# A change to a kernel

A Trainium2 kernel in raw Bass. Each change is traced through the code before it is run; then its result is given, and at the end why.

## The inputs

From the reference program:

~~~python
kernel_name = 'mk_metaformer_d1_conv_nchw512_r4_11ce72'
~~~

The reference program's inputs, by name, type and shape:

~~~text
x: float32 [4, 128, 16, 16]
L0_conv_gamma: float32 [128]
L0_conv_beta: float32 [128]
L0_conv_Wqkv: float32 [384, 128]
L0_conv_bqkv: float32 [384]
L0_conv_Wproj: float32 [128, 128]
L0_conv_bproj: float32 [128]
L0_ffn_qidx: int32 [128, 128]
L0_ffn_scales: float32 [1024]
L0_ffn_W: float32 [128, 128]
~~~

## The kernel

This version passes the check below. Parts that the changes do not touch are left out, as marked.

~~~python
from contextlib import ExitStack
import concourse.bass as bass
from concourse import mybir
ALU = mybir.AluOpType
ACT = mybir.ActivationFunctionType
AX_X = mybir.AxisListType.X
F32 = mybir.dt.float32
I32 = mybir.dt.int32
NF4 = [-1.0, -0.6961928009986877, -0.5250730514526367, -0.39491748809814453, -0.28444138169288635,
       -0.18477343022823334, -0.09105003625154495, 0.0, 0.07958029955625534, 0.16093020141124725,
       0.24611230194568634, 0.33791524171829224, 0.44070982933044434, 0.5626170039176941,
       0.7229568362236023, 1.0]
NF4_BLOCK = 16
EPS_CHANNEL = 1e-6
EPS_ATTN = 1e-5
EPS_FFN = 1e-5
def metaformer_kernel(nc, x, gamma, beta, wqkv, bqkv, wproj, bproj, qidx, scales, wffn, out):
    B, C, HH, WW = x.shape
    T = HH * WW
    NH = 8
    D = C // NH
    P = 128
    NT = T // P
    GH = 4
    R = P // GH
    NG = NH // GH
    NGRP = B * NG
    NB = B * NH
    NJ = T // R
    NE = 12
    L = B - 1
    assert C == P and NT == 2 and D == 16 and T == 256 and R == 2 * D and B == 4
    MROW = (D, 0)
    x_v = x.rearrange("b c h w -> b c (h w)")
    out_v = out.rearrange("b c h w -> b c (h w)")
    col = lambda v: v.rearrange("(c a) -> c a", a=1)
    with ExitStack() as ctx:
        def sb(name, shape, dt=F32):
            return ctx.enter_context(nc.sbuf_tensor(name, shape, dt))
        def pb(name, shape):
            return ctx.enter_context(nc.psum_tensor(name, shape, F32))
        def sem(name):
            return ctx.enter_context(nc.semaphore(name))
        xs = sb("xs", [P, B, T])
        xb = sb("xb", [P, B, T])
        ident, cmat, avg = sb("ident", [P, P]), sb("cmat", [P, P]), sb("avg", [P, P])
        gcol, bcol, bpcol = sb("gcol", [P, 1]), sb("bcol", [P, 1]), sb("bpcol", [P, 1])
        braw, bsum = sb("braw", [P, 3]), sb("bsum", [P, 3])
        mask, ones = sb("mask", [P, NG]), sb("ones", [P, NG])
        bpv = sb("bpv", [P, 1])
        Q, K, V = range(3)
        bqk = sb("bqk", [P, 2, NG])
        wqkv_n = sb("wqkv_n", [P, 3, C])
        wproj_n, wffn_n = sb("wproj_n", [P, C]), sb("wffn_n", [P, C])
        wqk_t = sb("wqk_t", [P, 2, C])
        wv_t = sb("wv_t", [P, C])
# ... lines 57 to 67 left out
        qt = sb("qt", [P, B, NG, T])
# ... lines 69 to 81 left out
        S0, S1, S2, E0, E1, OB, MA, MB = (pb(n, [P, 2 * T]) for n in ("S0", "S1", "S2", "E0", "E1", "OB", "MA", "MB"))
        x_in = [sem(f"x_in{b}") for b in range(B)]
        wqk_in, wv_in, gamma_in, beta_in, braw_in, bv_in = (
            sem(n) for n in ("wqk_in", "wv_in", "gamma_in", "beta_in", "braw_in", "bv_in"))
        wproj_in, wffn_in, nf4_in, bproj_in = sem("wproj_in"), sem("wffn_in"), sem("nf4_in"), sem("bproj_in")
        avg_ok, fill_ok, ident_ok, cmat_ok, eps_ok = (sem(n) for n in ("avg_ok", "fill_ok", "ident_ok", "cmat_ok", "eps_ok"))
        vones_ok, mask_ok, bsum_ok, bv_ok, bqk_ok = (sem(n) for n in ("vones_ok", "mask_ok", "bsum_ok", "bv_ok", "bqk_ok"))
        pe_bb, pe_bv, pe_bpv, bpv_ok, xb_ok = (sem(n) for n in ("pe_bb", "pe_bv", "pe_bpv", "bpv_ok", "xb_ok"))
        nf4_step, lora_ok = sem("nf4_step"), sem("lora_ok")
        pe_w, pe_wv, wqk_ok, wv_ok, pe_w2, w2_ok, pe_wx, wx_ok = (
            sem(n) for n in ("pe_w", "pe_wv", "wqk_ok", "wv_ok", "pe_w2", "w2_ok", "pe_wx", "wx_ok"))
        pe_w2c, w2c_ok, pe_wl, wl_ok = (sem(n) for n in ("pe_w2c", "w2c_ok", "pe_wl", "wl_ok"))
        pe_c1, sq1_ok, pe_v1, ln1_ok, rs1_ok, tc_ok = (
            sem(n) for n in ("pe_c1", "sq1_ok", "pe_v1", "ln1_ok", "rs1_ok", "tc_ok"))
        pe_k, pe_q, k_ok, k1_ok, q_ok, pe_v, v_ok = (
            sem(n) for n in ("pe_k", "pe_q", "k_ok", "k1_ok", "q_ok", "pe_v", "v_ok"))
# ... lines 98 to 108 left out
        UNITS = (NB - 2 * GH) // 2
        FIRST_LATE = NB - 2 * GH
        def max_heads(u):
            return (2 * GH + 2 * u, 2 * GH + 2 * u + 1)
        def exp_heads(u):
            g, r = divmod(u, 2)
            return (GH * g + 2, GH * g + 3) if r == 0 else (GH * g, GH * g + 1)
        EXP_ORDER = [v for u in range(UNITS) for v in exp_heads(u)] + list(range(FIRST_LATE, NB))
        EXP_AT = {v: n for n, v in enumerate(EXP_ORDER)}
        def max_bank(v):
            return (S0, S1, S2, OB)[v % GH] if v < 2 * GH else (S0, S1, S2)[(v - 2 * GH) % 3]
        def max_before(v):
            return v - GH if v < 2 * GH + 3 else v - 3
        def exp_bank(n):
            return (E0, E1)[n % 2] if n < FIRST_LATE else (S0, E0, E1, S1, S2, S0, E0, E1)[n - FIRST_LATE]
        CENTER1, VAR1 = (None, None, None, 0), (None, None, None, 1)
        KQ, VAL = (None, None, 1, 3), (None, 2, 4, 9)
        DIVIDE, PROJ = (5, 8), (6, 9)
        CENTER2, VAR2, GATE = (7, 10), (8, 11), (8,)
        W2, W2C, WL = 5, 7, 11
        LATE_G, LATE_B = NGRP - 3, L - 1
        def av_at(u):
            g, r = divmod(u - 2, 2)
            return g if r == 0 and 0 <= g < LATE_G else None
        def due(units, u):
            return units.index(u) if u in units else None
        def front(b):
            return (E0, E1, E0, OB)[b]
        LA, LX, LG = (E0, S0), (S1, S2), (OB, E1)
        def x1_bank(b):
            return S1 if b == LATE_B else MB
        block = ctx.enter_context(nc.Block())
        @block.sync
        def _(sp):
            sp.dma_start(xs[:, 0, :], x_v[0]).then_inc(x_in[0], 16)
            w_v = wqkv.rearrange("(h p d) c -> p h d c", h=NH, p=3)
            for part in (K, Q):
                sp.dma_start(wqkv_n[:, part, :], w_v[part]).then_inc(wqk_in, 16)
            sp.dma_start(xs[:, 1, :], x_v[1]).then_inc(x_in[1], 16)
            sp.dma_start(wqkv_n[:, V, :], w_v[V]).then_inc(wv_in, 16)
            sp.dma_start(xs[:, 2, :], x_v[2]).then_inc(x_in[2], 16)
            sp.dma_start(wproj_n[:, :], wproj).then_inc(wproj_in, 16)
            sp.dma_start(wffn_n[:, :], wffn).then_inc(wffn_in, 16)
            sp.dma_start(qidx_i[:, :], qidx).then_inc(nf4_in, 16)
            sp.dma_start(scale_s[:, :], scales.rearrange("(o j) -> o j", o=P)).then_inc(nf4_in, 16)
            sp.dma_start(xs[:, 3, :], x_v[3]).then_inc(x_in[3], 16)
            with nc.allow_non_contiguous_dma(reason="the maxima, one element per partition, into rows"):
                for v in range(NB):
                    g, i = divmod(v, GH)
                    b, gi = divmod(g, NG)
                    row = R * i + MROW[gi]
                    sp.wait_ge(max_ok, v + 1)
                    sp.dma_start(qt[row:row + 1, b, gi, :], mx[:, v, :]).then_inc(m_in[g], 16)
            for b in range(L):
                sp.wait_ge(res_ok, b + 1)
                sp.dma_start(out_v[b], res[:, b, :]).then_inc(stored, 16)
            for t in range(NT):
                sp.wait_ge(last_res, t + 1)
                sp.dma_start(out_v[L][:, t * P:(t + 1) * P], res[:, L, t * P:(t + 1) * P]).then_inc(stored, 16)
            sp.wait_ge(stored, 16 * (L + NT))
        @block.gpsimd
        def _(pool):
            pool.wait_ge(fill_ok, 1)
            pool.affine_select(out=cmat[:, :], in_=cmat[:, :], compare_op=ALU.not_equal, fill=1.0 - 1.0 / C, base=0,
                               pattern=[[-1, P]], channel_multiplier=1).then_inc(cmat_ok, 1)
            pool.wait_ge(fill_ok, 2)
            pool.affine_select(out=ident[:, :], in_=ident[:, :], compare_op=ALU.not_equal, fill=1.0, base=0,
                               pattern=[[-1, P]], channel_multiplier=1).then_inc(ident_ok, 1)
            with nc.allow_non_contiguous_dma(reason="small vectors, one element per partition"):
                pool.dma_start(braw[:, V:V + 1], bqkv.rearrange("(h p d a) -> p h d a", h=NH, p=3, a=1)[V]).then_inc(bv_in, 16)
                pool.dma_start(bpcol[:, :], col(bproj)).then_inc(bproj_in, 16)
            pool.memset(vp[:, :, :, :, D:R].rearrange("p b t h r -> p (b t h) r"), 1.0).then_inc(vones_ok, 1)
            pool.wait_ge(nf4_in, 32)
            pool.tensor_copy(qidx_f[:, :], qidx_i[:, :]).then_inc(nf4_step, 1)
            pool.wait_ge(nf4_step, 1)
            for k, value in enumerate(NF4):
                pool.tensor_scalar(pick[:, k, :], qidx_f[:, :], float(k), value, ALU.is_equal, ALU.mult).then_inc(nf4_step, 1)
            pool.wait_ge(bpv_ok, 1)
            for b in range(B):
                pool.wait_ge(x_in[b], 16)
                pool.tensor_scalar(xb[:, b, :], xs[:, b, :], bpv[:, 0:1], None, ALU.add).then_inc(xb_ok, 1)
            n, half = 1 + len(NF4), len(NF4) // 2
            while half:
                pool.wait_ge(nf4_step, n)
                pool.tensor_tensor(pick[:, 0:half, :], pick[:, 0:half, :], pick[:, half:2 * half, :], ALU.add).then_inc(nf4_step, 1)
                n, half = n + 1, half // 2
            pool.wait_ge(nf4_step, n)
            pool.tensor_tensor(lora_s[:, :, :], pick[:, 0, :].rearrange("o (j k) -> o j k", k=NF4_BLOCK),
                               scale_s[:, :].unsqueeze(2).to_broadcast([P, C // NF4_BLOCK, NF4_BLOCK]),
                               ALU.mult).then_inc(lora_ok, 1)
            for b in range(L):
                pool.wait_ge(fr_ok, b + 1)
                pool.tensor_tensor(res[:, b, :], fr[:, b, :], x1c[:, b, :], ALU.add).then_inc(res_ok, 1)
        @block.scalar
        def _(act):
            act.preload_act_table_set("natural_log_exp_and_others")
            with nc.allow_non_contiguous_dma(reason="small vectors, one element per partition"):
                b_v = bqkv.rearrange("(h p d a) -> p h d a", h=NH, p=3, a=1)
                act.dma_start(bcol[:, :], col(beta)).then_inc(beta_in, 16)
                for part in (Q, K):
                    act.dma_start(braw[:, part:part + 1], b_v[part]).then_inc(braw_in, 16)
                act.dma_start(gcol[:, :], col(gamma)).then_inc(gamma_in, 16)
            act.wait_ge(eps_ok, 2)
            def square1(b):
                act.wait_ge(pe_c1, b + 1)
                act.activation(sq1[:, b, :], front(b)[:, 0:T], ACT.Square).then_inc(sq1_ok, 1)
            def rstd1(b):
                act.wait_ge(pe_v1, b + 1)
                act.activation(ln1v[:, b, :], front(b)[:, T:2 * T], ACT.Ln, bias=eps1[:, 0:1], scale=1.0 + EPS_ATTN).then_inc(ln1_ok, 1)
                act.wait_ge(ln1_ok, b + 1)
                act.activation(rs1[:, b, :], ln1v[:, b, :], ACT.Exp, scale=-0.5).then_inc(rs1_ok, 1)
            def keep_q(b):
                act.wait_ge(pe_q, b + 1)
                for gi in range(NG):
                    act.activation(qt[:, b, gi, :], MA[:, T:2 * T], ACT.Identity, bias=bqk[:, Q, gi:gi + 1],
                                   scale=mask[:, gi:gi + 1]).then_inc(q_ok, 1)
            def keep_k1():
                act.wait_ge(pe_k, 2)
                for gi in range(NG):
                    act.activation(kt[:, 1, gi, :], MB[:, 0:T], ACT.Identity, bias=bqk[:, K, gi:gi + 1],
                                   scale=mask[:, gi:gi + 1]).then_inc(k1_ok, 1)
            def keep_v(b):
                act.wait_ge(pe_v, b + 1)
                if b == 0:
                    act.wait_ge(vones_ok, 1)
                act.activation(vp[:, b, :, :, 0:D].rearrange("p t h d -> p (t h) d"),
                               MA[:, 0:T].rearrange("p (x d) -> p x d", d=D), ACT.Copy).then_inc(v_ok, 1)
            def exponential(v):
                n = EXP_AT[v]
                act.wait_ge(pe_s, n + 1)
                if v >= NE:
                    act.wait_ge(pe_av, (v - NE) // GH + 1)
                act.activation(ex[:, v % NE, :, :].rearrange("p t q -> p (t q)"), exp_bank(n)[:, :], ACT.Exp,
                               scale=float(D) ** -0.5).then_inc(ex_ok, 1)
            def square2(b):
                act.wait_ge(pe_c2, b + 1)
                act.activation(sq2[:, b, :], MA[:, 0:T], ACT.Square).then_inc(sq2_ok, 1)
            def rstd2(b):
                act.wait_ge(pe_v2, b + 1)
                act.activation(ln2v[:, b, :], MA[:, T:2 * T], ACT.Ln, bias=eps2[:, 0:1]).then_inc(ln2_ok, 1)
                act.wait_ge(ln2_ok, b + 1)
                act.activation(rs2[:, b, :], ln2v[:, b, :], ACT.Exp, scale=-0.5).then_inc(rs2_ok, 1)
            square1(0)
            rstd1(0)
            square1(1)
            act.wait_ge(bqk_ok, 2)
            keep_q(0)
            rstd1(1)
            square1(2)
            rstd1(2)
            keep_q(1)
            keep_k1()
            keep_v(0)
            act.wait_ge(pe_wx, 1)
            act.activation(wx_t[:, :, :].rearrange("c a o -> c (a o)"), E1[:, 0:T], ACT.Copy).then_inc(wx_ok, 1)
            for u in range(UNITS):
                for v in exp_heads(u):
                    exponential(v)
                if u == 0:
                    act.wait_ge(pe_bpv, 1)
                    act.wait_ge(bproj_in, 16)
                    act.activation(bpv[:, :], MA[:, 0:1], ACT.Identity, bias=bpcol[:, 0:1]).then_inc(bpv_ok, 1)
                b = due(VAL, u)
                if b is not None:
                    keep_v(b)
                b = due(CENTER1, u)
                if b is not None:
                    square1(b)
# ... lines 277 to 282 left out
                b = due(CENTER2, u)
                if b is not None:
                    square2(b)
                b = due(VAR2, u)
                if b is not None:
                    rstd2(b)
            for v in range(FIRST_LATE, NB):
                exponential(v)
            rstd2(2)
            def last_square(t):
                act.wait_ge(last_c2, t + 1)
                act.activation(sq2[:, L, t * P:(t + 1) * P], LX[t][:, 0:P], ACT.Square).then_inc(last_sq, 1)
            def last_log(t):
                act.wait_ge(last_v2, t + 1)
                act.activation(ln2v[:, L, t * P:(t + 1) * P], LX[t][:, T:T + P], ACT.Ln, bias=eps2[:, 0:1]).then_inc(last_ln, 1)
            def last_rstd(t):
                act.wait_ge(last_ln, t + 1)
                act.activation(rs2[:, L, t * P:(t + 1) * P], ln2v[:, L, t * P:(t + 1) * P], ACT.Exp, scale=-0.5).then_inc(last_rs, 1)
# ... lines 301 to 307 left out
        def _(dve):
            dve.memset(avg[:, :], 1.0 / C).then_inc(avg_ok, 1)
            dve.memset(cmat[:, :], -1.0 / C).then_inc(fill_ok, 1)
            dve.memset(ident[:, :], 0.0).then_inc(fill_ok, 1)
            dve.memset(eps1[:, :], EPS_ATTN * EPS_CHANNEL).then_inc(eps_ok, 1)
            dve.memset(eps2[:, :], EPS_FFN).then_inc(eps_ok, 1)
            dve.wait_ge(ident_ok, 1)
            dve.tensor_reduce(mask[:, :], ident[:, :].rearrange("p (i g d) -> p g i d", i=GH, g=NG), mybir.AxisListType.XY,
                              ALU.add).then_inc(mask_ok, 1)
            for gi in range(NG):
                dve.tensor_reduce(ones[:, gi:gi + 1], ident[:, MROW[gi]:P:R], AX_X, ALU.add).then_inc(mask_ok, 1)
            dve.wait_ge(pe_w, 1)
            dve.tensor_copy(wqk_t[:, :, :].rearrange("c a o -> c (a o)"), S2[:, 0:2 * C]).then_inc(wqk_ok, 1)
            def scale1(b):
                dve.wait_ge(rs1_ok, b + 1)
                if b == 0:
                    dve.wait_ge(gamma_in, 16)
                dve.scalar_tensor_tensor(tc[:, b, :], front(b)[:, 0:T], gcol[:, 0:1], rs1[:, b, :],
                                         ALU.mult, ALU.mult).then_inc(tc_ok, 1)
            def keep_k(b):
                dve.wait_ge(pe_k, b + 1)
                for gi in range(NG):
                    dve.tensor_scalar(kt[:, b, gi, :], MB[:, 0:T], mask[:, gi:gi + 1], bqk[:, K, gi:gi + 1],
                                      ALU.mult, ALU.add).then_inc(k_ok, 1)
            def maximum(v):
                dve.wait_ge(pe_max, v + 1)
                dve.tensor_reduce(mx[:, v, :], max_bank(v)[:, :].rearrange("p (t k) -> p t k", t=NT),
                                  AX_X, ALU.max, negate=True).then_inc(max_ok, 1)
            def turn_o(g):
                b, gi = divmod(g, NG)
                dve.wait_ge(pe_av, g + 1)
                dve.transpose(ob[:, b, gi, :, :].rearrange("p j e -> p (j e)"),
                              OB[:, gi * T:(gi + 1) * T]).then_inc(ob_ok, 1)
            def divide(b):
                dve.wait_ge(ob_ok, NG * (b + 1))
                dve.reciprocal(rden[:, b, :, :], ob[:, b, :, :, D].rearrange("p g j -> p j g")).then_inc(rden_ok, 1)
                dve.wait_ge(rden_ok, b + 1)
                dve.tensor_tensor(on[:, b, :, :, :], ob[:, b, :, :, 0:D].rearrange("p g j d -> p j g d"),
                                  rden[:, b, :, :].unsqueeze(3).to_broadcast([P, NJ, NG, D]), ALU.mult).then_inc(on_ok, 1)
                dve.wait_ge(on_ok, b + 1)
                dve.transpose(ot[:, b, :], on[:, b, :, :, :].rearrange("p j g d -> p (j g d)")).then_inc(ot_ok, 1)
            def keep_x1(b):
                dve.wait_ge(pe_x1, b + 1)
                dve.wait_ge(xb_ok, b + 1)
                dve.tensor_tensor(x1c[:, b, :], x1_bank(b)[:, 0:T], xb[:, b, :], ALU.add).then_inc(x1_ok, 1)
            def scale2(b):
                dve.wait_ge(pe_f, b + 1)
                dve.wait_ge(rs2_ok, b + 1)
                dve.tensor_tensor(fr[:, b, :], MB[:, T:2 * T], rs2[:, b, :], ALU.mult).then_inc(fr_ok, 1)
            dve.wait_ge(pe_bb, 1)
            dve.wait_ge(braw_in, 32)
            dve.tensor_tensor(bsum[:, 0:2], S1[:, 0:2], braw[:, 0:2], ALU.add).then_inc(bsum_ok, 1)
            dve.wait_ge(bsum_ok, 1)
            dve.wait_ge(mask_ok, 3)
            dve.tensor_scalar(bqk[:, Q, :], mask[:, :], bsum[:, Q:Q + 1], None, ALU.mult).then_inc(bqk_ok, 1)
            dve.scalar_tensor_tensor(bqk[:, K, :], mask[:, :], bsum[:, K:K + 1], ones[:, :], ALU.mult, ALU.add).then_inc(bqk_ok, 1)
            scale1(0)
            dve.wait_ge(pe_wv, 1)
            dve.tensor_copy(wv_t[:, :], S2[:, 2 * C:3 * C]).then_inc(wv_ok, 1)
            dve.wait_ge(bqk_ok, 2)
            keep_k(0)
            scale1(1)
            dve.wait_ge(pe_bv, 1)
            dve.wait_ge(bv_in, 16)
            dve.tensor_tensor(bsum[:, V:V + 1], MB[:, T:T + 1], braw[:, V:V + 1], ALU.add).then_inc(bv_ok, 1)
            for v in (0, 1):
                maximum(v)
            for v in (2, 3):
                maximum(v)
            scale1(2)
            for v in range(GH, 2 * GH):
                maximum(v)
            for u in range(UNITS):
                b = due(GATE, u - 1)
                if b is not None:
                    scale2(b)
                for v in max_heads(u):
                    maximum(v)
                b = due(KQ, u)
# ... lines 387 to 394 left out
                if u == W2:
                    dve.wait_ge(pe_w2, 1)
                    dve.tensor_copy(w2_t[:, :], OB[:, 0:C]).then_inc(w2_ok, 1)
                b = due(DIVIDE, u)
                if b is not None:
                    divide(b)
                b = due(PROJ, u)
                if b is not None:
                    keep_x1(b)
                if u == W2C:
                    dve.wait_ge(pe_w2c, 1)
                    dve.tensor_copy(w2c_t[:, :], OB[:, 0:C]).then_inc(w2c_ok, 1)
            dve.wait_ge(pe_wl, 1)
            dve.tensor_copy(wl_t[:, :, :].rearrange("c a o -> c (a o)"), OB[:, 0:T]).then_inc(wl_ok, 1)
            turn_o(LATE_G)
            divide(LATE_B)
# ... lines 411 to 413 left out
            dve.wait_ge(pe_c2, LATE_B + 1)
            dve.tensor_copy(cen[:, :], MA[:, 0:T]).then_inc(cen_ok, 1)
            dve.wait_ge(cen_ok, 1)
            dve.tensor_tensor(sq2[:, LATE_B, :], cen[:, :], cen[:, :], ALU.mult).then_inc(late_sq, 1)
            H = NJ // NT
            for t in range(NT):
# ... lines 420 to 432 left out
            for t in range(NT):
# ... lines 434 to 438 left out
                dve.tensor_tensor(fr[:, L, t * P:(t + 1) * P], LG[t][:, T:T + P], rs2[:, L, t * P:(t + 1) * P],
                                  ALU.mult).then_inc(last_fr, 1)
                dve.wait_ge(last_fr, t + 1)
                dve.wait_ge(last_x1c, t + 1)
                dve.tensor_tensor(res[:, L, t * P:(t + 1) * P], fr[:, L, t * P:(t + 1) * P], x1c[:, L, t * P:(t + 1) * P],
                                  ALU.add).then_inc(last_res, 1)
        @block.tensor
        def _(pe):
            free = {}
            def take(bank, sem_, value):
                if bank.name in free:
                    pe.wait_ge(*free[bank.name])
                free[bank.name] = (sem_, value)
            def turn(dst, src):
                return pe.transpose(dst, src, ident[:, :])
            def keep_warm(n):
                for _ in range(n):
                    pe.matmul(S0[:, 0:P // 2], avg[:, :], avg[:, 0:P // 2], start=True, stop=True)
            def center1(b):
                pe.wait_ge(x_in[b], 16)
                if b == L:
                    pe.wait_ge(max_ok, 2 * GH)
                take(front(b), tc_ok, b + 1)
                pe.matmul(front(b)[:, 0:T], cmat[:, :], xs[:, b, :], start=True, stop=True).then_inc(pe_c1, 1)
            def var1(b):
                pe.wait_ge(sq1_ok, b + 1)
                pe.matmul(front(b)[:, T:2 * T], avg[:, :], sq1[:, b, :], start=True, stop=True).then_inc(pe_v1, 1)
            def project_k(b):
                pe.wait_ge(tc_ok, b + 1)
                if b == 1:
                    take(MB, k1_ok, NG)
                else:
                    take(MB, k_ok, NG * max(b, 1))
                pe.matmul(MB[:, 0:T], wqk_t[:, K, :], tc[:, b, :], start=True, stop=True).then_inc(pe_k, 1)
            def project_q(b):
                pe.wait_ge(tc_ok, b + 1)
                take(MA, q_ok, NG * (b + 1))
                pe.matmul(MA[:, T:2 * T], wqk_t[:, Q, :], tc[:, b, :], start=True, stop=True).then_inc(pe_q, 1)
            def values_of(b):
                take(MA, v_ok, b + 1)
                for t in range(NT):
                    last = pe.matmul(MA[:, t * C:(t + 1) * C], tc[:, b, t * P:(t + 1) * P],
                                     wv_t[:, :], start=True, stop=True)
                last.then_inc(pe_v, 1)
            def score_max(v, t):
                g, i = divmod(v, GH)
                b, gi = divmod(g, NG)
                r, n = R * i, (D, R)[gi]
                if t == 0:
                    if v >= GH:
                        pe.wait_ge(max_ok, max_before(v) + 1)
                    if i == 0:
                        if b == 1:
                            pe.wait_ge(k1_ok, gi + 1)
                        else:
                            pe.wait_ge(k_ok, NG * max(b - 1, 0) + gi + 1)
                        pe.wait_ge(q_ok, g + 1)
                last = pe.matmul(max_bank(v)[:, t * T:(t + 1) * T], qt[r:r + n, b, gi, t:T:NT], kt[r:r + n, b, gi, :],
                                 start=True, stop=True)
                if t == NT - 1:
                    last.then_inc(pe_max, 1)
            def score_exp(v, t):
                g, i = divmod(v, GH)
                b, gi = divmod(g, NG)
                r, n = R * i, (D + 1, R)[gi]
                at = EXP_AT[v]
                if t == 0:
                    if at % GH == 0:
                        pe.wait_ge(m_in[g], 16 * GH)
                    if at == 0:
                        pe.wait_ge(tc_ok, 3)
                    elif at == 1:
                        pe.wait_ge(wx_ok, 1)
                    elif at < FIRST_LATE:
                        pe.wait_ge(ex_ok, at - 1)
                    elif at == FIRST_LATE:
                        pe.wait_ge(max_ok, NB - 2)
                    elif at < FIRST_LATE + 3:
                        pe.wait_ge(ex_ok, at - 2)
                    elif at < FIRST_LATE + 5:
                        pe.wait_ge(max_ok, NB + at - FIRST_LATE - 4)
                    else:
                        pe.wait_ge(ex_ok, at - 4)
                last = pe.matmul(exp_bank(at)[:, t * T:(t + 1) * T], kt[r:r + n, b, gi, t * P:(t + 1) * P],
                                 qt[r:r + n, b, gi, :], start=True, stop=True)
                if t == NT - 1:
                    last.then_inc(pe_s, 1)
            def weigh(g):
                b, gi = divmod(g, NG)
                pe.wait_ge(ex_ok, GH * (g + 1))
                pe.wait_ge(v_ok, b + 1)
                take(OB, ob_ok, g + 1)
                for t in range(NT):
                    for i in range(GH):
                        last = pe.matmul(OB[R * i:R * i + R, gi * T:(gi + 1) * T], vp[:, b, t, NG * i + gi, :],
                                         ex[:, (GH * g + i) % NE, t, :], start=(t == 0), stop=(t == NT - 1))
                last.then_inc(pe_av, 1)
            def weigh_last(h):
                q = slice(h * P, (h + 1) * P)
                for t in range(NT):
                    for i in range(GH):
                        last = pe.matmul(LA[h][R * i:R * i + R, 0:P], vp[:, L, t, NG * i + 1, :],
                                         ex[:, (NB - GH + i) % NE, t, q], start=(t == 0), stop=(t == NT - 1))
                last.then_inc(last_av, 1)
            def project_o(b):
                pe.wait_ge(ot_ok, b + 1)
                if b == LATE_B:
                    pe.wait_ge(ex_ok, FIRST_LATE + GH)
                take(x1_bank(b), x1_ok, b + 1)
                pe.matmul(x1_bank(b)[:, 0:T], wproj_t, ot[:, b, :], start=True, stop=True).then_inc(pe_x1, 1)
            def center2(b):
                pe.wait_ge(x1_ok, b + 1)
                take(MA, *((late_sq, 1) if b == LATE_B else (sq2_ok, b + 1)))
                pe.matmul(MA[:, 0:T], cmat[:, :], x1c[:, b, :], start=True, stop=True).then_inc(pe_c2, 1)
            def var2(b):
                if b == LATE_B:
                    pe.wait_ge(late_sq, 1)
                else:
                    pe.wait_ge(sq2_ok, b + 1)
                take(MA, rs2_ok, b + 1)
                pe.matmul(MA[:, T:2 * T], avg[:, :], sq2[:, b, :], start=True, stop=True).then_inc(pe_v2, 1)
            def feed(b):
                take(MB, fr_ok, b + 1)
                pe.matmul(MB[:, T:2 * T], w2c_t[:, :], x1c[:, b, :], start=True, stop=True).then_inc(pe_f, 1)
            pe.wait_ge(avg_ok, 1)
            keep_warm(9)
            pe.wait_ge(cmat_ok, 1)
            center1(0)
            pe.wait_ge(wqk_in, 32)
            pe.wait_ge(ident_ok, 1)
            for part in (Q, K):
                last = turn(S2[:, part * C:(part + 1) * C], wqkv_n[:, part, :])
            last.then_inc(pe_w, 1)
            var1(0)
            pe.wait_ge(beta_in, 16)
            pe.wait_ge(wqk_ok, 1)
            for part in (Q, K):
                last = pe.matmul(S1[:, part:part + 1], wqk_t[:, part, :], bcol[:, :], start=True, stop=True)
            last.then_inc(pe_bb, 1)
            center1(1)
            pe.wait_ge(wv_in, 16)
            turn(S2[:, 2 * C:3 * C], wqkv_n[:, V, :]).then_inc(pe_wv, 1)
            keep_warm(2)
            project_q(0)
            project_k(0)
            var1(1)
            center1(2)
            for t in range(NT):
                for v in range(GH):
                    score_max(v, t)
            pe.wait_ge(k_ok, NG)
            pe.wait_ge(wv_ok, 1)
            take(MB, bv_ok, 1)
            pe.matmul(MB[:, T:T + 1], wv_t[:, :], bcol[:, :], start=True, stop=True).then_inc(pe_bv, 1)
            var1(2)
            project_q(1)
            project_k(1)
            for t in range(NT):
                for v in (4, 5):
                    score_max(v, t)
            for t in range(NT):
                for v in (6, 7):
                    score_max(v, t)
            values_of(0)
            pe.wait_ge(wproj_in, 16)
            pe.wait_ge(wffn_in, 16)
            take(E1, wx_ok, 1)
            turn(E1[:, 0:C], wproj_n[:, :])
            turn(E1[:, C:2 * C], wffn_n[:, :]).then_inc(pe_wx, 1)
            for u in range(UNITS):
                for t in range(NT):
                    for v in max_heads(u):
                        score_max(v, t)
                    for v in exp_heads(u):
                        score_exp(v, t)
                if u == 0:
                    pe.wait_ge(wx_ok, 1)
                    pe.wait_ge(bv_ok, 1)
                    take(MA, bpv_ok, 1)
                    pe.matmul(MA[:, 0:1], wproj_t, bsum[:, V:V + 1], start=True, stop=True).then_inc(pe_bpv, 1)
                g = av_at(u)
                if g is not None:
                    weigh(g)
                b = due(VAL, u)
                if b is not None:
                    values_of(b)
                b = due(CENTER1, u)
                if b is not None:
                    center1(b)
# ... lines 628 to 631 left out
                if b is not None:
                    project_k(b)
                    project_q(b)
                b = due(GATE, u)
                if b is not None:
                    feed(b)
                b = due(PROJ, u)
                if b is not None:
                    project_o(b)
                b = due(CENTER2, u)
                if b is not None:
                    center2(b)
                b = due(VAR2, u)
                if b is not None:
                    var2(b)
                if u == W2:
                    pe.wait_ge(lora_ok, 1)
                    take(OB, w2_ok, 1)
                    pe.matmul(OB[:, 0:C], lora_s[:, :, :].rearrange("o j k -> o (j k)"), wffn_t,
                              start=True, stop=True).then_inc(pe_w2, 1)
                if u == W2C:
                    pe.wait_ge(w2_ok, 1)
                    take(OB, w2c_ok, 1)
                    pe.matmul(OB[:, 0:C], cmat[:, :], w2_t[:, :], start=True, stop=True).then_inc(pe_w2c, 1)
                if u == WL:
                    pe.wait_ge(w2c_ok, 1)
                    take(OB, wl_ok, 1)
                    pe.matmul(OB[:, 0:C], wproj_n[:, :], cmat[:, :], start=True, stop=True)
                    pe.matmul(OB[:, C:2 * C], wproj_n[:, :], w2c_t[:, :], start=True, stop=True).then_inc(pe_wl, 1)
            for t in range(NT):
                for v in range(FIRST_LATE, FIRST_LATE + GH):
                    score_exp(v, t)
            weigh(LATE_G)
            feed(1)
            for t in range(NT):
                for v in range(FIRST_LATE + GH, NB):
                    score_exp(v, t)
            project_o(LATE_B)
            weigh(LATE_G + 1)
            center2(LATE_B)
            pe.wait_ge(xb_ok, B)
            take(OB, last_res, NT)
            feed(LATE_B)
            pe.wait_ge(ex_ok, NB)
            weigh_last(0)
            var2(LATE_B)
# ... lines 678 to 680 left out
            def last_center(t):
                pe.wait_ge(last_ot, t + 1)
                pe.matmul(LX[t][:, 0:P], wl_t[:, 0, :], ot[:, L, t * P:(t + 1) * P], start=False, stop=True).then_inc(last_c2, 1)
            def last_var(t):
                pe.wait_ge(last_sq, t + 1)
                pe.matmul(LX[t][:, T:T + P], avg[:, :], sq2[:, L, t * P:(t + 1) * P], start=True, stop=True).then_inc(last_v2, 1)
            def last_feed(t):
                pe.matmul(LG[t][:, T:T + P], wl_t[:, 1, :], ot[:, L, t * P:(t + 1) * P], start=False, stop=True).then_inc(last_f, 1)
            def last_project(t):
                pe.matmul(LG[t][:, 0:P], wproj_t, ot[:, L, t * P:(t + 1) * P], start=True, stop=True).then_inc(last_x1, 1)
# ... lines 691 to 701 left out
_INS = ['x', 'L0_conv_gamma', 'L0_conv_beta', 'L0_conv_Wqkv', 'L0_conv_bqkv', 'L0_conv_Wproj', 'L0_conv_bproj',
        'L0_ffn_qidx', 'L0_ffn_scales', 'L0_ffn_W']
def kernel(**inputs):
# ... lines 705 to 710 left out
    for name in _INS:
        a = _np.ascontiguousarray(inputs[name])
        arrays[f"in_{name}_dram"] = a
        args.append(nc.dram_tensor(f"in_{name}_dram", a.shape, _mybir.dt.from_np(a.dtype), kind="ExternalInput").ap())
    shape = inputs['x'].shape
    out = nc.dram_tensor("out_0_dram", shape, _mybir.dt.float32, kind="ExternalOutput").ap()
# ... lines 717 to 720 left out
~~~

## The check

Each version is built for the chip and then run in the instruction-level simulator with its race detector on. The run must end, and the outputs must be finite and agree with the reference within bounds. A version can fail by a data race, a semaphore race, a deadlock, NaN or inf, wrong values, a read of memory that it has not written, or a refusal by the build. The simulator fills memory that was never written with NaN and refuses most reads of bytes that still belong to an earlier tile.

## Change 1, to the kernel above

~~~diff
--- before.py
+++ after.py
@@ -44,7 +44,8 @@
         xs = sb("xs", [P, B, T])
         xb = sb("xb", [P, B, T])
         ident, cmat, avg = sb("ident", [P, P]), sb("cmat", [P, P]), sb("avg", [P, P])
-        gcol, bcol, bpcol = sb("gcol", [P, 1]), sb("bcol", [P, 1]), sb("bpcol", [P, 1])
+        gcol, bpcol, brow = sb("gcol", [P, 1]), sb("bpcol", [P, 1]), sb("brow", [P, C])
+        wb, wbsum = sb("wb", [P, 3, C]), sb("wbsum", [P, 3])
         braw, bsum = sb("braw", [P, 3]), sb("bsum", [P, 3])
         mask, ones = sb("mask", [P, NG]), sb("ones", [P, NG])
         bpv = sb("bpv", [P, 1])
@@ -85,8 +86,9 @@
             sem(n) for n in ("wqk_in", "wv_in", "gamma_in", "beta_in", "braw_in", "bv_in"))
         wproj_in, wffn_in, nf4_in, bproj_in = sem("wproj_in"), sem("wffn_in"), sem("nf4_in"), sem("bproj_in")
         avg_ok, fill_ok, ident_ok, cmat_ok, eps_ok = (sem(n) for n in ("avg_ok", "fill_ok", "ident_ok", "cmat_ok", "eps_ok"))
-        vones_ok, mask_ok, bsum_ok, bv_ok, bqk_ok = (sem(n) for n in ("vones_ok", "mask_ok", "bsum_ok", "bv_ok", "bqk_ok"))
-        pe_bb, pe_bv, pe_bpv, bpv_ok, xb_ok = (sem(n) for n in ("pe_bb", "pe_bv", "pe_bpv", "bpv_ok", "xb_ok"))
+        vones_ok, mask_ok, wb_ok, wbsum_ok, bsum_ok, bv_ok, bqk_ok = (
+            sem(n) for n in ("vones_ok", "mask_ok", "wb_ok", "wbsum_ok", "bsum_ok", "bv_ok", "bqk_ok"))
+        pe_bpv, bpv_ok, xb_ok = sem("pe_bpv"), sem("bpv_ok"), sem("xb_ok")
         nf4_step, lora_ok = sem("nf4_step"), sem("lora_ok")
         pe_w, pe_wv, wqk_ok, wv_ok, pe_w2, w2_ok, pe_wx, wx_ok = (
             sem(n) for n in ("pe_w", "pe_wv", "wqk_ok", "wv_ok", "pe_w2", "w2_ok", "pe_wx", "wx_ok"))
@@ -122,9 +124,9 @@
         def exp_bank(n):
             return (E0, E1)[n % 2] if n < FIRST_LATE else (S0, E0, E1, S1, S2, S0, E0, E1)[n - FIRST_LATE]
         CENTER1, VAR1 = (None, None, None, 0), (None, None, None, 1)
-        KQ, VAL = (None, None, 1, 3), (None, 2, 4, 9)
-        DIVIDE, PROJ = (5, 8), (6, 9)
-        CENTER2, VAR2, GATE = (7, 10), (8, 11), (8,)
+        KQ, VAL = (None, None, 1, 3), (None, 3, 5, 9)
+        DIVIDE, PROJ = (4, 8), (5, 9)
+        CENTER2, VAR2, GATE = (7, 11), (9,), (11,)
         W2, W2C, WL = 5, 7, 11
         LATE_G, LATE_B = NGRP - 3, L - 1
         def av_at(u):
@@ -135,6 +137,8 @@
         def front(b):
             return (E0, E1, E0, OB)[b]
         LA, LX, LG = (E0, S0), (S1, S2), (OB, E1)
+        def qv_bank(b):
+            return OB if b == L else MA
         def x1_bank(b):
             return S1 if b == LATE_B else MB
         block = ctx.enter_context(nc.Block())
@@ -175,8 +179,8 @@
             pool.affine_select(out=ident[:, :], in_=ident[:, :], compare_op=ALU.not_equal, fill=1.0, base=0,
                                pattern=[[-1, P]], channel_multiplier=1).then_inc(ident_ok, 1)
             with nc.allow_non_contiguous_dma(reason="small vectors, one element per partition"):
+                pool.dma_start(bpcol[:, :], col(bproj)).then_inc(bproj_in, 16)
                 pool.dma_start(braw[:, V:V + 1], bqkv.rearrange("(h p d a) -> p h d a", h=NH, p=3, a=1)[V]).then_inc(bv_in, 16)
-                pool.dma_start(bpcol[:, :], col(bproj)).then_inc(bproj_in, 16)
             pool.memset(vp[:, :, :, :, D:R].rearrange("p b t h r -> p (b t h) r"), 1.0).then_inc(vones_ok, 1)
             pool.wait_ge(nf4_in, 32)
             pool.tensor_copy(qidx_f[:, :], qidx_i[:, :]).then_inc(nf4_step, 1)
@@ -203,8 +207,8 @@
         def _(act):
             act.preload_act_table_set("natural_log_exp_and_others")
             with nc.allow_non_contiguous_dma(reason="small vectors, one element per partition"):
+                act.dma_start(brow[:, :], beta.rearrange("(a c) -> a c", a=1).broadcast_to([P, C])).then_inc(beta_in, 16)
                 b_v = bqkv.rearrange("(h p d a) -> p h d a", h=NH, p=3, a=1)
-                act.dma_start(bcol[:, :], col(beta)).then_inc(beta_in, 16)
                 for part in (Q, K):
                     act.dma_start(braw[:, part:part + 1], b_v[part]).then_inc(braw_in, 16)
                 act.dma_start(gcol[:, :], col(gamma)).then_inc(gamma_in, 16)
@@ -220,7 +224,7 @@
             def keep_q(b):
                 act.wait_ge(pe_q, b + 1)
                 for gi in range(NG):
-                    act.activation(qt[:, b, gi, :], MA[:, T:2 * T], ACT.Identity, bias=bqk[:, Q, gi:gi + 1],
+                    act.activation(qt[:, b, gi, :], qv_bank(b)[:, T:2 * T], ACT.Identity, bias=bqk[:, Q, gi:gi + 1],
                                    scale=mask[:, gi:gi + 1]).then_inc(q_ok, 1)
             def keep_k1():
                 act.wait_ge(pe_k, 2)
@@ -232,7 +236,7 @@
                 if b == 0:
                     act.wait_ge(vones_ok, 1)
                 act.activation(vp[:, b, :, :, 0:D].rearrange("p t h d -> p (t h) d"),
-                               MA[:, 0:T].rearrange("p (x d) -> p x d", d=D), ACT.Copy).then_inc(v_ok, 1)
+                               qv_bank(b)[:, 0:T].rearrange("p (x d) -> p x d", d=D), ACT.Copy).then_inc(v_ok, 1)
             def exponential(v):
                 n = EXP_AT[v]
                 act.wait_ge(pe_s, n + 1)
@@ -258,19 +262,22 @@
             rstd1(2)
             keep_q(1)
             keep_k1()
-            keep_v(0)
             act.wait_ge(pe_wx, 1)
             act.activation(wx_t[:, :, :].rearrange("c a o -> c (a o)"), E1[:, 0:T], ACT.Copy).then_inc(wx_ok, 1)
+            keep_v(0)
             for u in range(UNITS):
                 for v in exp_heads(u):
                     exponential(v)
+                b = due(VAR2, u)
+                if b is not None:
+                    rstd2(b)
+                b = due(VAL, u)
+                if b is not None:
+                    keep_v(b)
                 if u == 0:
                     act.wait_ge(pe_bpv, 1)
                     act.wait_ge(bproj_in, 16)
                     act.activation(bpv[:, :], MA[:, 0:1], ACT.Identity, bias=bpcol[:, 0:1]).then_inc(bpv_ok, 1)
-                b = due(VAL, u)
-                if b is not None:
-                    keep_v(b)
                 b = due(CENTER1, u)
                 if b is not None:
                     square1(b)
@@ -283,10 +290,10 @@
                 b = due(CENTER2, u)
                 if b is not None:
                     square2(b)
-                b = due(VAR2, u)
-                if b is not None:
-                    rstd2(b)
-            for v in range(FIRST_LATE, NB):
+            for v in range(FIRST_LATE, FIRST_LATE + GH):
+                exponential(v)
+            rstd2(1)
+            for v in range(FIRST_LATE + GH, NB):
                 exponential(v)
             rstd2(2)
             def last_square(t):
@@ -316,8 +323,21 @@
                               ALU.add).then_inc(mask_ok, 1)
             for gi in range(NG):
                 dve.tensor_reduce(ones[:, gi:gi + 1], ident[:, MROW[gi]:P:R], AX_X, ALU.add).then_inc(mask_ok, 1)
+            dve.wait_ge(beta_in, 16)
+            dve.wait_ge(wqk_in, 32)
+            dve.tensor_tensor(wb[:, Q:K + 1, :], wqkv_n[:, Q:K + 1, :], brow[:, :].unsqueeze(1).to_broadcast([P, 2, C]),
+                              ALU.mult).then_inc(wb_ok, 1)
+            dve.wait_ge(wb_ok, 1)
+            dve.tensor_reduce(wbsum[:, Q:K + 1], wb[:, Q:K + 1, :], AX_X, ALU.add).then_inc(wbsum_ok, 1)
             dve.wait_ge(pe_w, 1)
             dve.tensor_copy(wqk_t[:, :, :].rearrange("c a o -> c (a o)"), S2[:, 0:2 * C]).then_inc(wqk_ok, 1)
+            dve.wait_ge(wbsum_ok, 1)
+            dve.wait_ge(braw_in, 32)
+            dve.tensor_tensor(bsum[:, Q:K + 1], wbsum[:, Q:K + 1], braw[:, Q:K + 1], ALU.add).then_inc(bsum_ok, 1)
+            dve.wait_ge(bsum_ok, 1)
+            dve.wait_ge(mask_ok, 3)
+            dve.tensor_scalar(bqk[:, Q, :], mask[:, :], bsum[:, Q:Q + 1], None, ALU.mult).then_inc(bqk_ok, 1)
+            dve.scalar_tensor_tensor(bqk[:, K, :], mask[:, :], bsum[:, K:K + 1], ones[:, :], ALU.mult, ALU.add).then_inc(bqk_ok, 1)
             def scale1(b):
                 dve.wait_ge(rs1_ok, b + 1)
                 if b == 0:
@@ -354,33 +374,25 @@
                 dve.wait_ge(pe_f, b + 1)
                 dve.wait_ge(rs2_ok, b + 1)
                 dve.tensor_tensor(fr[:, b, :], MB[:, T:2 * T], rs2[:, b, :], ALU.mult).then_inc(fr_ok, 1)
-            dve.wait_ge(pe_bb, 1)
-            dve.wait_ge(braw_in, 32)
-            dve.tensor_tensor(bsum[:, 0:2], S1[:, 0:2], braw[:, 0:2], ALU.add).then_inc(bsum_ok, 1)
-            dve.wait_ge(bsum_ok, 1)
-            dve.wait_ge(mask_ok, 3)
-            dve.tensor_scalar(bqk[:, Q, :], mask[:, :], bsum[:, Q:Q + 1], None, ALU.mult).then_inc(bqk_ok, 1)
-            dve.scalar_tensor_tensor(bqk[:, K, :], mask[:, :], bsum[:, K:K + 1], ones[:, :], ALU.mult, ALU.add).then_inc(bqk_ok, 1)
             scale1(0)
             dve.wait_ge(pe_wv, 1)
-            dve.tensor_copy(wv_t[:, :], S2[:, 2 * C:3 * C]).then_inc(wv_ok, 1)
+            dve.tensor_copy(wv_t[:, :], S1[:, 0:C]).then_inc(wv_ok, 1)
             dve.wait_ge(bqk_ok, 2)
             keep_k(0)
             scale1(1)
-            dve.wait_ge(pe_bv, 1)
+            dve.wait_ge(wv_in, 16)
+            dve.tensor_tensor(wb[:, V, :], wqkv_n[:, V, :], brow[:, :], ALU.mult).then_inc(wb_ok, 1)
+            dve.wait_ge(wb_ok, 2)
+            dve.tensor_reduce(wbsum[:, V:V + 1], wb[:, V, :], AX_X, ALU.add).then_inc(wbsum_ok, 1)
+            for v in range(GH):
+                maximum(v)
+            dve.wait_ge(wbsum_ok, 2)
             dve.wait_ge(bv_in, 16)
-            dve.tensor_tensor(bsum[:, V:V + 1], MB[:, T:T + 1], braw[:, V:V + 1], ALU.add).then_inc(bv_ok, 1)
-            for v in (0, 1):
-                maximum(v)
-            for v in (2, 3):
-                maximum(v)
+            dve.tensor_tensor(bsum[:, V:V + 1], wbsum[:, V:V + 1], braw[:, V:V + 1], ALU.add).then_inc(bv_ok, 1)
             scale1(2)
             for v in range(GH, 2 * GH):
                 maximum(v)
             for u in range(UNITS):
-                b = due(GATE, u - 1)
-                if b is not None:
-                    scale2(b)
                 for v in max_heads(u):
                     maximum(v)
                 b = due(KQ, u)
@@ -398,6 +410,9 @@
                 b = due(DIVIDE, u)
                 if b is not None:
                     divide(b)
+                b = due(GATE, u)
+                if b is not None:
+                    scale2(b)
                 b = due(PROJ, u)
                 if b is not None:
                     keep_x1(b)
@@ -453,7 +468,7 @@
                 return pe.transpose(dst, src, ident[:, :])
             def keep_warm(n):
                 for _ in range(n):
-                    pe.matmul(S0[:, 0:P // 2], avg[:, :], avg[:, 0:P // 2], start=True, stop=True)
+                    pe.matmul(S0[:, 0:P], avg[:, :], avg[:, :], start=True, stop=True)
             def center1(b):
                 pe.wait_ge(x_in[b], 16)
                 if b == L:
@@ -471,13 +486,12 @@
                     take(MB, k_ok, NG * max(b, 1))
                 pe.matmul(MB[:, 0:T], wqk_t[:, K, :], tc[:, b, :], start=True, stop=True).then_inc(pe_k, 1)
             def project_q(b):
-                pe.wait_ge(tc_ok, b + 1)
-                take(MA, q_ok, NG * (b + 1))
-                pe.matmul(MA[:, T:2 * T], wqk_t[:, Q, :], tc[:, b, :], start=True, stop=True).then_inc(pe_q, 1)
+                take(qv_bank(b), q_ok, NG * (b + 1))
+                pe.matmul(qv_bank(b)[:, T:2 * T], wqk_t[:, Q, :], tc[:, b, :], start=True, stop=True).then_inc(pe_q, 1)
             def values_of(b):
-                take(MA, v_ok, b + 1)
+                take(qv_bank(b), v_ok, b + 1)
                 for t in range(NT):
-                    last = pe.matmul(MA[:, t * C:(t + 1) * C], tc[:, b, t * P:(t + 1) * P],
+                    last = pe.matmul(qv_bank(b)[:, t * C:(t + 1) * C], tc[:, b, t * P:(t + 1) * P],
                                      wv_t[:, :], start=True, stop=True)
                 last.then_inc(pe_v, 1)
             def score_max(v, t):
@@ -561,7 +575,7 @@
                 take(MB, fr_ok, b + 1)
                 pe.matmul(MB[:, T:2 * T], w2c_t[:, :], x1c[:, b, :], start=True, stop=True).then_inc(pe_f, 1)
             pe.wait_ge(avg_ok, 1)
-            keep_warm(9)
+            keep_warm(4)
             pe.wait_ge(cmat_ok, 1)
             center1(0)
             pe.wait_ge(wqk_in, 32)
@@ -570,58 +584,54 @@
                 last = turn(S2[:, part * C:(part + 1) * C], wqkv_n[:, part, :])
             last.then_inc(pe_w, 1)
             var1(0)
-            pe.wait_ge(beta_in, 16)
-            pe.wait_ge(wqk_ok, 1)
-            for part in (Q, K):
-                last = pe.matmul(S1[:, part:part + 1], wqk_t[:, part, :], bcol[:, :], start=True, stop=True)
-            last.then_inc(pe_bb, 1)
             center1(1)
             pe.wait_ge(wv_in, 16)
-            turn(S2[:, 2 * C:3 * C], wqkv_n[:, V, :]).then_inc(pe_wv, 1)
+            turn(S1[:, 0:C], wqkv_n[:, V, :]).then_inc(pe_wv, 1)
             keep_warm(2)
+            pe.wait_ge(wqk_ok, 1)
+            project_k(0)
             project_q(0)
-            project_k(0)
             var1(1)
             center1(2)
             for t in range(NT):
                 for v in range(GH):
                     score_max(v, t)
-            pe.wait_ge(k_ok, NG)
-            pe.wait_ge(wv_ok, 1)
-            take(MB, bv_ok, 1)
-            pe.matmul(MB[:, T:T + 1], wv_t[:, :], bcol[:, :], start=True, stop=True).then_inc(pe_bv, 1)
             var1(2)
+            project_k(1)
             project_q(1)
-            project_k(1)
-            for t in range(NT):
-                for v in (4, 5):
-                    score_max(v, t)
-            for t in range(NT):
-                for v in (6, 7):
-                    score_max(v, t)
-            values_of(0)
             pe.wait_ge(wproj_in, 16)
             pe.wait_ge(wffn_in, 16)
             take(E1, wx_ok, 1)
             turn(E1[:, 0:C], wproj_n[:, :])
             turn(E1[:, C:2 * C], wffn_n[:, :]).then_inc(pe_wx, 1)
+            pe.wait_ge(wv_ok, 1)
+            for t in range(NT):
+                for v in (4, 5):
+                    score_max(v, t)
+            values_of(0)
+            for t in range(NT):
+                for v in (6, 7):
+                    score_max(v, t)
             for u in range(UNITS):
                 for t in range(NT):
                     for v in max_heads(u):
                         score_max(v, t)
                     for v in exp_heads(u):
                         score_exp(v, t)
+                g = av_at(u)
+                if g is not None:
+                    weigh(g)
+                b = due(VAR2, u)
+                if b is not None:
+                    var2(b)
+                b = due(VAL, u)
+                if b is not None:
+                    values_of(b)
                 if u == 0:
                     pe.wait_ge(wx_ok, 1)
                     pe.wait_ge(bv_ok, 1)
                     take(MA, bpv_ok, 1)
                     pe.matmul(MA[:, 0:1], wproj_t, bsum[:, V:V + 1], start=True, stop=True).then_inc(pe_bpv, 1)
-                g = av_at(u)
-                if g is not None:
-                    weigh(g)
-                b = due(VAL, u)
-                if b is not None:
-                    values_of(b)
                 b = due(CENTER1, u)
                 if b is not None:
                     center1(b)
@@ -632,18 +642,6 @@
                 if b is not None:
                     project_k(b)
                     project_q(b)
-                b = due(GATE, u)
-                if b is not None:
-                    feed(b)
-                b = due(PROJ, u)
-                if b is not None:
-                    project_o(b)
-                b = due(CENTER2, u)
-                if b is not None:
-                    center2(b)
-                b = due(VAR2, u)
-                if b is not None:
-                    var2(b)
                 if u == W2:
                     pe.wait_ge(lora_ok, 1)
                     take(OB, w2_ok, 1)
@@ -653,6 +651,15 @@
                     pe.wait_ge(w2_ok, 1)
                     take(OB, w2c_ok, 1)
                     pe.matmul(OB[:, 0:C], cmat[:, :], w2_t[:, :], start=True, stop=True).then_inc(pe_w2c, 1)
+                b = due(GATE, u)
+                if b is not None:
+                    feed(b)
+                b = due(PROJ, u)
+                if b is not None:
+                    project_o(b)
+                b = due(CENTER2, u)
+                if b is not None:
+                    center2(b)
                 if u == WL:
                     pe.wait_ge(w2c_ok, 1)
                     take(OB, wl_ok, 1)
@@ -662,6 +669,7 @@
                 for v in range(FIRST_LATE, FIRST_LATE + GH):
                     score_exp(v, t)
             weigh(LATE_G)
+            var2(1)
             feed(1)
             for t in range(NT):
                 for v in range(FIRST_LATE + GH, NB):
~~~

### Trace

1. Hunks in order.
- Buffers: `bcol` goes; `brow [P,C]`, `wb [P,3,C]`, `wbsum [P,3]` arrive.
- Semaphores: `pe_bb`, `pe_bv` go; `wb_ok`, `wbsum_ok` arrive.
- Schedule: VAL (None,3,5,9), DIVIDE (4,8), PROJ (5,9), CENTER2 (7,11), VAR2 (9,), GATE (11,). `qv_bank(3)` is OB, otherwise MA.
- Pool: two loads swapped. ACT: beta is loaded broadcast into `brow`.
- ACT: `keep_q`/`keep_v` read `qv_bank`; `keep_v(0)` follows the `wx_t` copy; `rstd2`, `keep_v` move before bpv; `rstd2(1)` sits between late exponentials.
- DVE: Q/K bias by multiply and reduce; V likewise; `wv_t` comes from S1; `scale2` moves.
- PE: keep_warm width and count; `project_q` loses its `tc_ok` wait; bias matmuls removed; K before Q; V transpose into S1; wx, values, VAR2, VAL, GATE, PROJ, CENTER2 reordered; `var2(1)` after `weigh(LATE_G)`.

2. New bias arithmetic. `wqkv_n[:, part, :]` has output channel on partitions and C on the free axis, so `wb = wqkv_n * brow` and a sum over X give W·beta per partition, the same quantity the removed matmul with `bcol` gave. The reduce output is [P,2] from [P,2,C]; V gives [P,1]. All operands are SBUF fp32 from partition 0. `brow` is written by the beta DMA; DVE waits `beta_in` 16 and `wqk_in` 32 (both loads), and later `wv_in` 16. Chained DVE ops wait: `wb_ok` 1, `wbsum_ok` 1, `bsum_ok` 1, then `wb_ok` 2, `wbsum_ok` 2. `braw` Q/K is covered by `braw_in` 32, V by `bv_in` 16. `mask_ok` reaches 3 before `bqk`. The source AP `broadcast_to([P, C])` has step 0 on the source, which the Trainium skill's DMA page permits; that the method exists on this AP is not shown.

3. Removed PE block carried `beta_in` and `wqk_ok` waits. Does `project_k(0)` still see `wqk_t`? `pe.wait_ge(wqk_ok, 1)` stands just before it. The removed `wv_ok` wait reappears before `score_max(4..)`, ahead of `values_of(0)`. `project_q` without `tc_ok`: every call follows `project_k(b)` for the same b on PE, which waits `tc_ok` b+1. Closed.

4. V transpose in S1. Next PE write to S1 is `score_max(1,0)`. The preceding `score_max(0,0)` waits `k_ok` 1, incremented by `keep_k(0)`, which DVE issues after the `wv_t` copy. DVE is strict FIFO and, by the Trainium skill's VectorE page, the next op starts only after the pipe empties; that page's stale-data warning concerns a reader of a prior write, whereas here the earlier op is a PSUM read. That page also says an op that is not held may start earlier. Could the copy's read still be in flight at `k_ok` 1? `bqk_ok` is an older wait, but `keep_k(0)` comes later in the FIFO and increments `k_ok` only on completing, so the copy has finished reading. S2 is overwritten by `score_max(2,0)` after `wqk_ok` 1. Meanwhile the DVE copy from S2 and the PE transpose into S1 use different banks. Closed.

5. MA chain under `take`: q(0) sets `q_ok` 2; q(1) waits it, sets 4; `values_of(0)` waits 4, sets `v_ok` 1; bpv waits 1, sets `bpv_ok`; u=1 q(2) waits that, sets `q_ok` 6; u=3 values(1) waits 6; u=5 values(2) waits `v_ok` 2; u=7 center2(0) waits `v_ok` 3; u=9 var2(0) waits `sq2_ok` 1; u=11 center2(1) waits `rs2_ok` 1; var2(1) waits `sq2_ok` 2; center2(2) waits `rs2_ok` 2; var2(2) waits `late_sq`. Every reader is covered.

6. OB chain. center1(3) at u=0 waits `max_ok` 8, sets `tc_ok` 4. u=2 weigh(0) waits it, sets `ob_ok` 1. u=3 q(3) waits `ob_ok` 1, writes OB[:,T:2T], sets `q_ok` 8. u=4 weigh(1) waits 8, sets `ob_ok` 2. u=5 W2 waits that; u=6 weigh(2) waits `w2_ok`; u=7 W2C waits `ob_ok` 3; u=8 weigh(3) waits `w2c_ok`; u=9 values(3) waits `ob_ok` 4, sets `v_ok` 4; u=10 weigh(4) waits 4; u=11 WL waits `ob_ok` 5. No accumulation group is open when another `start=True` hits OB, since PE issues each group whole.

7. MB chain: k(0), k(1) waits `k_ok` 2, k(2) waits `k1_ok` 2, k(3) waits `k_ok` 4, project_o(0) at u=5 waits 6, project_o(1) at u=9 waits `x1_ok` 1, feed(0) at u=11 waits `x1_ok` 2, feed(1) waits `fr_ok` 1. `feed(0)` reads `w2c_t`: PE already waited `w2c_ok` at weigh(3), u=8. Closed.

8. Could the reordering deadlock at the start? ACT runs keep_q(1), keep_k1, wx, keep_v(0); PE issues k(1), q(1), wx turns (E1 waits `tc_ok` 2), scores 4 and 5, values(0). DVE's maxima 0–3 come before scale1(2), and PE's scores 0–3 need only `k_ok`/`q_ok` of batch 0. E1's wait on scale1(1) precedes the maxima. No cycle.

9. Loop cycles. u=3: ACT keep_v(1) needs `pe_v` 2; values(1) needs `q_ok` 6 from u=1. PE q(3) needs turn_o(0). The ACT KQ/VAR1 and DVE KQ/turn calls are partly left out, and were not edited except through the schedule. u=4: divide(0) needs `ob_ok` 2, weigh(1) is at u=4 with `ex_ok` 8 from units 0–3. u=5: PE W2 then project_o(0); DVE the w2 copy then keep_x1(0), which needs `xb_ok`, fed by `bpv_ok` from u=0. u=9: PE var2(0), values(3), project_o(1) with `ot_ok` 2 from u=8; ACT rstd2(0), keep_v(3) in the same order. u=11: PE feed(0), center2(1), WL; DVE scale2(0) has `rs2_ok` 1 already.

10. Tail. PE: scores 24–27, weigh(5) (`ex_ok` 24, `wl_ok`), var2(1) (`sq2_ok` 2 from ACT u=11), feed(1). ACT exponentials 24–27 need `pe_av` 4 only, then rstd2(1) meets `pe_v2` 2. Scores 28–31 need `max_ok` 32 or `ex_ok` 25 and up. project_o(2) needs `ex_ok` 28, available without rstd2(1). center2(2) waits `rs2_ok` 2, which ACT gives. DVE lines 411–413 are left out; a scale2(1) there meets `rs2_ok` 2 without depending on later PE work. No cycle appears.

11. keep_warm now writes S0[:,0:128] from `avg`, after `avg_ok`; nobody reads S0 before `score_max(0)`. SBUF growth is about 2 KiB per partition. `weigh` V waits: weigh(2) needs `v_ok` 2 (u=3), weigh(4) needs 3 (u=5), the late ones 4 (u=9). All met.

12. Weighing: no fault was found in the printed lines. The riskiest new access is batch 3's Q in OB between weigh(0) and weigh(1), closed by `take(qv_bank(b), q_ok, NG * (b + 1))`, which waits `ob_ok` 1 and makes weigh(1) wait `q_ok` 8. A residual risk is the S1 reuse and the unseen lines. The forecast is a pass.

Verdict before the run: it passes the check (chance of passing: 88 in 100).

### Result

The version passed the check.

## Why change 1 passed

A near version failed with a data race:

~~~text
PsumBankConflict: PSUM bank conflict (core 0): PE WRITE(S2) and the earlier DVE READ(S2) both use PSUM bank 2, partitions 0-31, and nothing orders them: the earlier instruction is DVE instruction #11 and engine PE is only synchronized with DVE instructions through #5.
Prior Instruction I-386 : DVE TensorCopy wait:S[pe_w]>=1 out=[dt.float32@wqk_t_set:[[256, 128], [1, 256]]] in=[dt.float32@S2_set:[[512, 128], [1, 256]]]  update:S[wqk_ok]++1
[cut]
~~~

From that version to this one:

~~~diff
--- before.py
+++ after.py
@@ -377,5 +377,5 @@
             scale1(0)
             dve.wait_ge(pe_wv, 1)
-            dve.tensor_copy(wv_t[:, :], S2[:, 2 * C:3 * C]).then_inc(wv_ok, 1)
+            dve.tensor_copy(wv_t[:, :], S1[:, 0:C]).then_inc(wv_ok, 1)
             dve.wait_ge(bqk_ok, 2)
             keep_k(0)
@@ -587,5 +587,5 @@
             center1(1)
             pe.wait_ge(wv_in, 16)
-            turn(S2[:, 2 * C:3 * C], wqkv_n[:, V, :]).then_inc(pe_wv, 1)
+            turn(S1[:, 0:C], wqkv_n[:, V, :]).then_inc(pe_wv, 1)
             keep_warm(2)
             pe.wait_ge(wqk_ok, 1)
~~~

The easiest place to break was the V transpose. Change 1 deletes the bias matmuls together with the `pe.wait_ge(wqk_ok, 1)` before them. In the kernel before it, that wait let `turn(S2[:, 2 * C:3 * C], ...)` follow DVE's copy of `S2[:, 0:2 * C]`. Now PE waits `wqk_ok` only after the transpose.

What keeps it right is `turn(S1[:, 0:C], wqkv_n[:, V, :])`. With the bias matmuls gone, nothing uses S1 earlier, so the copy from S2 and the transpose touch different banks. PE next writes S2 in `score_max(2, 0)`, after `wqk_ok`.

The near version still transposes into S2. Its message names DVE instruction #11, the TensorCopy into `wqk_t`, and a PE write to S2, with PE synchronized only through DVE #5. Counting DVE instructions, the five memsets are #1 to #5, and the copy is #11. The message does not name the PE write, but it is the V `turn`: the Q and K turns come before the `pe_w` that the copy waits for, PE writes S2 nowhere else before its wait on `wqk_ok`, and the two versions differ only there and in the matching copy to `wv_t`.

The deciding rule is in the PSUM skill page and the message: engines must be ordered per bank and quadrant, so columns 0 to 255 and 256 to 383 of one bank still conflict. The effect on a chip was not run.

The trace in hindsight. Step 4 decided it: the copy reads S2 while the transpose writes S1, "different banks". It did not say that the wait removed in step 3 was what had protected S2.

Step 10 is false in "need `pe_av` 4 only": `exponential` also waits `pe_s`, 25 to 28 for heads 24 to 27, which PE issues before `weigh(5)`. Step 11 is false in "the late ones 4 (u=9)": `weigh(5)` needs `v_ok` 3, and only `weigh(6)` needs 4. Step 6 is false in "No accumulation group is open when another `start=True` hits OB, since PE issues each group whole": `weigh` starts the groups for i = 1 to 3 while the earlier ones are still open in OB, and they are safe because each lies in its own 32-partition quadrant. None of these changes the outcome.

Steps 9 and 10 rested partly on left-out lines. Step 4's finish-before-`k_ok` argument is partly inference. The pass settles those doubts for the checker, and the `broadcast_to` doubt for the build.

To carry over. When a change deletes a PE block that holds a semaphore wait, check whether a later PE write to the same PSUM bank relied on that wait to follow another engine's read, even at disjoint columns.
